# A change to a kernel

A Trainium2 kernel in raw Bass. Each change is traced through the code before it is run; then its result is given, and at the end why.

## The inputs

From the reference program:

~~~python
kernel_name = 'mk_adaln_d1_jaxref_r4_91c680'
~~~

The reference program's inputs, by name, type and shape:

~~~text
L0_attn_x: float32 [16, 512, 256]
L0_attn_Wq: float32 [512, 256]
L0_attn_Wkv_down: float32 [64, 256]
L0_attn_Wk_up: float32 [512, 64]
L0_attn_Wv_up: float32 [512, 64]
L0_attn_Wo: float32 [256, 512]
L0_ffn_Wr: float32 [256, 8]
L0_ffn_br: float32 [8]
L0_ffn_W1: float32 [8, 256, 1024]
L0_ffn_b1: float32 [8, 1024]
L0_ffn_W2: float32 [8, 1024, 256]
L0_ffn_b2: float32 [8, 256]
L0_ffn_gamma: float32 [256]
L0_ffn_beta: float32 [256]
L0_ffn_token_mask: int32 [4, 512]
L0_c: float32 [16, 256]
L0_wmod: float32 [256, 1536]
~~~

## The kernel

This version passes the check below. Parts that the changes do not touch are left out, as marked.

~~~python
import math
from contextlib import ExitStack
import concourse.bass as bass
from concourse import mybir
F32, F32R = mybir.dt.float32, mybir.dt.float32r
U32, I32 = mybir.dt.uint32, mybir.dt.int32
ALU, ACT, AX = mybir.AluOpType, mybir.ActivationFunctionType, mybir.AxisListType
P = 128
NB, T, D = 16, 512, 256
H, R = 8, 64
KC = D // P
TC = T // P
NT = NB * T
NCH = NT // P
E, F = 8, 1024
CAP = -(-NT * 5 // (E * 4))
BLK = 256
# ... lines 18 to 20 left out
class Stream:
    def __init__(self, sem, per, step, base):
        self.sem, self.per, self.step, self.base = sem, per, step, base
    def done(self, ins):
        ins.then_inc(self.sem, self.step)
    def wait(self, eng, b, k):
        value = b * (self.per * self.step) + (k + 1) * self.step + self.base
        if not isinstance(value, int) or value > self.base:
            eng.wait_ge(self.sem, value)
# ... lines 30 to 37 left out
        self.sem, self.parity = sem, parity
    def done(self, ins):
        ins.then_inc(self.sem, 16)
    def wait(self, eng, b):
        eng.wait_ge(self.sem, b * 8 + (16 - 8 * self.parity))
class Chain:
    def __init__(self, eng, sem):
        self.eng, self.sem, self.n = eng, sem, 0
# ... lines 46 to 49 left out
def hi_lo_matmul(eng, out, lhs, rhs, first=True, last=True):
    eng.matmul(out, lhs[0], rhs[0], start=first, stop=False)
    eng.matmul(out, lhs[0], rhs[1], start=False, stop=False)
    return eng.matmul(out, lhs[1], rhs[0], start=False, stop=last)
def build_program(nc, ap, out):
    top = ExitStack()
    with top:
        def sb(name, shape, dt=F32, ctx=top):
            return ctx.enter_context(nc.sbuf_tensor(name, shape, dt))
        def sem(name, ctx=top):
            return ctx.enter_context(nc.semaphore(name))
        PS = top.enter_context(nc.psum_tensor("PS", [P, 8, 512], F32))
        h2_dram = nc.dram_tensor("h2_rows", [NT + SPARES, D + E], F32).ap()
        acc_dram = nc.dram_tensor("acc_rows", [NT + SPARES, D], F32).ap()
        mod_dram = nc.dram_tensor("mod_rows", [NB, 5, D], F32).ap()
        m = dict(PS=PS, h2_dram=h2_dram, acc_dram=acc_dram, mod_dram=mod_dram)
        m["X1"] = sb("X1", [P, NCH, D])
        m["IDENT"] = sb("IDENT", [P, P])
        m["LOGITS"] = sb("LOGITS", [P, NCH, E])
        m["SAME"] = sb("SAME", [P, P])
        with ExitStack() as attn:
            def sba(name, shape, dt=F32):
                return sb(name, shape, dt, attn)
            for k, shape, dt in (
# ... lines 74 to 76 left out
                    ("EPSC", [P, 2 * TC], F32), ("HALF", [P, 2 * TC], F32), ("ONE5", [P, 2 * TC], F32), ("NEG1", [P, 2 * TC], F32),
                    ("WR", [P, KC, E], F32), ("BR", [P, E], F32),
                    ("SA", [P, KC, NB], F32), ("CA1", [P, KC, NB], F32),
                    ("K2", [P, 2, T], F32R), ("Q2", [P, H, T], F32R),
                    ("V1", [P, 2, TC, R], F32), ("ONE", [P, R], F32)):
# ... lines 82 to 99 stand in the diff
    PS, IDENT, X1, LOGITS = m["PS"], m["IDENT"], m["X1"], m["LOGITS"]
    AH, AL, DH, DL, GH, GL, WR, BR = (m[k] for k in ("AH", "AL", "DH", "DL", "GH", "GL", "WR", "BR"))
    x_rows = ap["L0_attn_x"].rearrange("b (c p) n -> p (b c) n", p=P)
    NHI, NLO = sb("NHI", [P, KC, T], F32R), sb("NLO", [P, KC, T], F32R)
    MODB = sb("MODB", [P, 4, D])
    K1, K2 = sb("K1", [P, 2, T], F32R), m["K2"]
    V1, ONE = m["V1"], m["ONE"]
    Q1, Q2 = sb("Q1", [P, H, T], F32R), m["Q2"]
    NMAX, MROW = sb("NMAX", [P, 2, 2 * TC]), sb("MROW", [2 * TC, P], F32R)
    PF, SF = sb("PF", [P, 2 * TC, T]), sb("SF", [P, 2, 2, T])
    SPAN = (NB - 4) * TC * D
    def late(offset, *shape, rows=P):
        size = math.prod(shape)
        assert offset + size <= SPAN
        flat = X1[0:rows, 4 * TC:NCH, :].rearrange("p c n -> p (c n)")[:, offset:offset + size]
        if len(shape) == 2:
            return flat.rearrange("p (j n) -> p j n", j=shape[0])
        return flat
    WQ, WK, WD = late(0, H, D, rows=R), late(2048, H, R, rows=R), late(2560, D, rows=R)
    C, SG, ST = late(2816, D, rows=NB), late(3072, D, rows=NB), late(3328, KC, NB)
    DIFF, DIFM = late(3360, P).bitcast(I32), late(3488, P).bitcast(I32)
    WM, WO, WV = late(3616, KC, 6 * D), late(6688, KC, H * R), late(7712, H // 2, R)
    WOT, GB, MR = late(8224, H // 2, D), late(9248, 2, D, rows=NB), late(9760, 5, D, rows=NB)
    MA = late(11040, 2, D, rows=NB)
    ZERO = MODB[:, :, :].rearrange("p j n -> p (j n)")[:, 0:D + E]
    silu_ps = PS[:, 0, 0:KC * NB].rearrange("p (k b) -> p k b", k=KC)
    modt_ps = PS[:, 1, 0:4 * NB].rearrange("p (j b) -> p j b", j=4)
# ... lines 127 to 135 left out
    XF, RDEN = sb("XF", [P, T]), sb("RDEN", [P, T // 32])
    XH, XL = sb("XH", [P, H // 2, T], F32R), sb("XL", [P, H // 2, T], F32R)
    XN1, H2 = sb("XN1", [P, TC, D]), sb("H2", [P, TC, D])
    LTF = sb("LTF", [P, T])
    YT = sb("YT", [P, 2, D])
    NF, H2T = sb("NF", [P, KC, T]), sb("H2T", [P, TC, KC, P])
# ... lines 142 to 146 left out
    def S(name, per, step=1, base=1):
        streams.append(Stream(sem(name), per, step, base))
        return streams[-1]
    s_st, s_mx = S("st", UNITS), S("mx", UNITS)
    s_pv, s_den, s_sum = S("pv", TC * (H // 2)), S("den", H // 2), S("sum", (TC - 1) * H)
    s_mt, s_q, s_proj, s_n1t, s_lat, s_vt, s_h2t, s_lg = (
        S("mt", H // 2), S("q", 4), S("proj", TC), S("n1t", KC), S("lat", 1), S("vt", 1), S("h2t", TC), S("lg", 1))
    s_exp, s_qhi, s_latc, s_v, s_nf = S("exp", UNITS), S("qhi", 16), S("latc", 3), S("vv", 1), S("nf", KC)
    s_xn1, s_xn2, s_h2c, s_xhi, s_mrow = S("xn1", TC), S("xn2", TC), S("h2c", TC), S("xhi", H // 2), S("mrow", H // 2)
    s_mred, s_x, s_qlo, s_nhi, s_klo = S("mred", UNITS), S("x", 4 * (H // 2)), S("qlo", 8), S("nhi", KC), S("klo", 1)
    s_y, s_x1, s_lgc = S("y", TC), S("x1", TC), S("lgc", 1)
    s_xlo = S("xlo", H // 2)
    NORM_OPS = 9
    s_stat = [S("stat1", 2 * TC), S("stat2", 2 * TC)]
    s_norm = S("norm", NORM_OPS)
    s_hmul, s_hadd, s_gbb, s_nlo = S("hmul", TC), S("hadd", TC), S("gbb", TC), S("nlo", KC)
    s_xin = m["s_xin"]
    s_modin = [PairStream(sem(f"modin{j}"), j) for j in range(2)]
    s_mdma, m["s_h2out"] = S("mdma", H // 2, 16), S("h2out", 2, 16)
# ... lines 166 to 197 left out
    FREED = {"mrow": (s_mrow, 1, 0), "proj": (s_y, 1, 0), "q": (s_qlo, 2, 1), "n1t": (s_nf, 1, 0), "lat": (s_klo, 1, 0),
# ... lines 199 to 202 left out
    def exists(b):
        return not isinstance(b, int) or 0 <= b < NB
    def job_bank(job):
        return PS[:, 6 + banks[job], :]
    def final(b):
        return isinstance(b, int) and b == NB - 1
# ... lines 209 to 212 left out
    def wait_job_bank(eng, b, job):
        at = ORDER.index(job) - 1
        while True:
# ... lines 216 to 219 left out
            if banks[kind, idx, off] == banks[job] and exists(bb):
                stream, each, last = FREED[kind]
                stream.wait(eng, bb, idx * each + last)
# ... lines 223 to 226 left out
    def batches(eng, body, first=3, looped=NB - 6):
        only = bass.OrderedEngineSet([eng.engine])
        for b in range(-2, first):
            body(b, b % 2)
        with nc.Fori(0, looped // 2, engines=only, hint_back_edge=True) as i:
            for j in range(2):
                body(i * 2 + (first + j), (first + j) % 2)
        for b in range(first + looped, NB + 2):
            body(b, b % 2)
    with nc.Block() as block:
        @block.sync
        def _(sp):
# ... lines 239 to 252 left out
            for j, name in enumerate(("L0_ffn_gamma", "L0_ffn_beta")):
                sp.dma_start(GB[:, j, :], ap[name].partition_broadcast(NB)).then_inc(s_gb, 16)
# ... lines 255 to 287 left out
        @block.gpsimd
        def _(pool):
            pool.memset(IDENT[:, :], 0.0).then_inc(s_id, 1)
            pool.wait_ge(s_id, 1)
            pool.affine_select(out=IDENT[:, :], in_=IDENT[:, :], compare_op=ALU.not_equal, fill=1.0, base=0,
# ... lines 293 to 302 left out
            def norm_scale(b):
# ... lines 304 to 306 left out
                cols, k, st = slice(0 if new else TC, 2 * TC if old else TC), scale_of(b), s_norm
                mean, var = MV[:, cols, 0], MV[:, cols, 1]
                v, y, t, nmr = (x[:, cols] for x in (NV, NY, NTMP, NB1))
                eps, half, one5, neg1 = (x[:, cols] for x in (EPSC, HALF, ONE5, NEG1))
# ... lines 311 to 347 left out
            def body(b, par):
                for n in range(UNITS):
# ... lines 350 to 358 left out
                    for job in [x for x in ORDER if x[0] == "n1t" and (at_slot(x) + LAG["n1t"]) % UNITS == n]:
                        idx, jb = job[1], b + job[2]
                        if exists(jb):
                            s_nhi.wait(pool, jb, idx)
                            s_q.wait(pool, jb - 1, 3)
                            s_nlo.done(pool.tensor_tensor(NLO[:, idx, :], NF[:, idx, :], NHI[:, idx, :].bitcast(F32),
                                                          ALU.subtract))
                    if n % 8 == (XH_AT + 1) % 8:
                        xb, p = unit(b, n - XH_AT - 1)
                        p = p // 8
                        if exists(xb) and not (final(xb) and p == H // 2 - 1):
                            s_xhi.wait(pool, xb, p)
                            s_proj.wait(pool, xb - 1, TC - 1)
                            s_xlo.done(pool.tensor_tensor(XL[:, p, :], XF[:, :], XH[:, p, :].bitcast(F32), ALU.subtract))
# ... lines 373 to 386 left out
            s_xn2.wait(pool, NB - 1, TC - 1)
            for c in range(TC):
                add_beta(NB - 1, c)
        @block.scalar
        def _(act):
# ... lines 392 to 394 left out
            for j in range(2):
                act.activation(DH[:, :, j * R:(j + 1) * R], wdt_ps, ACT.Copy).then_inc(s_aset, 1)
            act.activation(C[:, 0:1], C[:, 1:2], ACT.Exp)
            def body(b, par):
                for n in range(UNITS):
                    at = (b, n) if isinstance(b, int) else None
                    if at == (-1, 8):
                        act.wait_ge(s_pset, A_DONE)
                        for k in range(KC):
                            act.activation(AH[:, k, :], PS[:, 4 + k, :], ACT.Copy, scale=float(R) ** -0.5).then_inc(s_aset, 1)
                        act.wait_ge(s_dset, SA_DONE)
                    if at == (-1, 12):
                        act.wait_ge(s_pset, WOT_T)
                        for j in range(2):
                            act.activation(WOT[:, 2 * j:2 * j + 2, :], PS[:, 3 * j, :].rearrange("p (j n) -> p j n", j=2),
                                           ACT.Copy).then_inc(s_aset, 1)
                    if at == (-1, 13):
                        act.wait_ge(s_pset, G_DONE)
                        for j in range(2):
                            act.activation(GH[:, 2 * j:2 * j + 2, :], PS[:, 3 * j, :].rearrange("p (j n) -> p j n", j=2),
                                           ACT.Copy).then_inc(s_aset, 1)
                    if at == (-1, 26):
                        act.wait_ge(s_pset, MODS)
                        for j, raw in ((0, PS[0:NB, 1, 0:D]), (2, PS[0:NB, 1, D:2 * D]), (1, PS[0:NB, 0, 0:D]), (4, PS[0:NB, 0, D:2 * D])):
                            act.activation(MR[:, j, :], raw, ACT.Copy).then_inc(s_aset, 1)
# ... lines 420 to 424 left out
                    for job, odds in [(job, odds) for job in ORDER for odds, lag in ACTS.get(job[0], ()) if (at_slot(job) + lag) % UNITS == n]:
# ... lines 426 to 432 left out
                        if kind == "mrow":
                            s_mt.wait(act, jb, idx)
                            s_mdma.wait(act, jb, idx - 1)
                            s_mrow.done(act.activation(MROW[:, :], bank[0:2 * TC, 0:P], ACT.Copy))
                        elif kind == "q":
                            s_q.wait(act, jb, idx)
                            s_st.wait(act, jb - 1, 8 * idx + 7)
                            for odd in odds:
                                for half in range(2):
                                    s_qhi.done(act.activation(Q1[half * R:(half + 1) * R, 2 * idx + odd, :],
                                                              bank[odd * R:(odd + 1) * R, :], ACT.Copy))
                        elif kind == "lat":
                            s_lat.wait(act, jb, 0)
                            s_st.wait(act, jb - 2, UNITS - 1)
                            s_latc.done(act.activation(K1[0:R, jp, :], bank[0:R, :], ACT.Copy))
                            s_vt.wait(act, jb - 1, 0)
                            s_latc.done(act.activation(LTF[:, :], bank, ACT.Copy))
                            s_latc.wait(act, jb, 0)
                            s_latc.done(act.activation(K2[0:R, jp, :], K1[0:R, jp, :].bitcast(F32), ACT.Copy))
                        elif kind == "vt":
                            s_vt.wait(act, jb, 0)
                            s_pv.wait(act, jb - 2, TC * (H // 2) - 1)
                            s_v.done(act.activation(V1[:, jp, :, :],
                                                      bank.rearrange("p (c r) -> p c r", c=TC)[:, :, 0:R], ACT.Copy))
# ... lines 457 to 461 left out
                        elif kind == "h2t":
                            s_h2t.wait(act, jb, idx)
                            s_lg.wait(act, jb - 1, 0)
                            s_h2c.done(act.activation(H2T[:, idx, :, :], bank[:, 0:D].rearrange("p (k n) -> p k n", k=KC),
                                                      ACT.Copy))
                    for _, pb in due((OUT_AT,), b, n):
                        row = snap(act, pb * T)
# ... lines 469 to 471 left out
                        for dram in (m["h2_dram"], m["acc_dram"]):
                            rows = dram[bass.ds(row, T), 0:D].rearrange("(c p) n -> p c n", p=P)
# ... lines 474 to 485 left out
                    if n % 8 == XH_AT % 8:
                        xb, p = unit(b, n - XH_AT)
                        p = p // 8
                        if exists(xb):
                            s_x.wait(act, xb, 4 * p + 3)
                            s_proj.wait(act, xb - 1, TC - 1)
                            s_xhi.done(act.activation(XH[:, p, :], XF[:, :], ACT.Copy))
            batches(act, body)
        @block.vector
        def _(dve):
# ... lines 496 to 508 left out
            def normalise(b, n, place):
# ... lines 510 to 522 left out
                elif (part, place) == (1, 1):
                    s_x.wait(dve, xb, 4 * p + 1)
                    s_x.done(dve.transpose(XF[:, :], RDEN[:, :].unsqueeze(2).broadcast_to([P, T // 32, 32])))
# ... lines 526 to 529 left out
            def finish(b, n):
                p = H // 2 - 1
                if n + UNITS == XH_AT + 8 * p + 1:
                    s_xhi.wait(dve, b, p)
                    s_proj.wait(dve, b - 1, TC - 1)
                    s_xlo.done(dve.tensor_tensor(XL[:, p, :], XF[:, :], XH[:, p, :].bitcast(F32), ALU.subtract))
# ... lines 536 to 546 left out
            def low_keys():
                dve.wait_ge(s_aset, DH_DONE)
                for j in range(2):
                    chain(dve.tensor_tensor(DL[:, :, j * R:(j + 1) * R], wdt_ps, DH[:, :, j * R:(j + 1) * R].bitcast(F32), ALU.subtract))
            def low_queries():
                dve.wait_ge(s_aset, AH_DONE)
                for k in range(KC):
                    chain(dve.scalar_tensor_tensor(out=AL[:, k, :], in0=PS[:, 4 + k, :], scalar=float(R) ** -0.5,
                                                   in1=AH[:, k, :].bitcast(F32), op0=ALU.mult, op1=ALU.subtract))
            def low_outputs():
                dve.wait_ge(s_aset, GH_DONE)
                for j in range(2):
                    chain(dve.tensor_tensor(GL[:, 2 * j:2 * j + 2, :], PS[:, 3 * j, :].rearrange("p (j n) -> p j n", j=2),
                                            GH[:, 2 * j:2 * j + 2, :].bitcast(F32), ALU.subtract))
# ... lines 561 to 575 left out
            def body(b, par):
                pb, pp, nb = b - 1, 1 - par, b + 2
                for n in range(UNITS):
# ... lines 579 to 609 left out
                    for job in [x for x in ORDER if (at_slot(x) + LAG[x[0]]) % UNITS == n]:
# ... lines 611 to 616 left out
                        if kind == "q":
                            for odd in range(2):
                                s_qhi.wait(dve, jb, 4 * idx + 2 * odd + 1)
                                h = 2 * idx + odd
                                s_qlo.done(dve.tensor_tensor(Q2[0:R, h, :], bank[odd * R:(odd + 1) * R, :],
                                                             Q1[odd * R:(odd + 1) * R, h, :].bitcast(F32), ALU.subtract))
# ... lines 623 to 636 left out
                        elif kind == "lat":
                            s_latc.wait(dve, jb, 1)
                            s_klo.done(dve.tensor_tensor(K1[R:P, jp, :], bank[R:P, :], K1[0:R, jp, :].bitcast(F32), ALU.subtract))
# ... lines 640 to 657 left out
        @block.tensor
        def _(pe):
            def project(b, job, pairs):
                rows = slice(job[1] * P, (job[1] + 1) * P)
# ... lines 662 to 667 left out
            for k in range(KC):
                last = pe.transpose(silu_ps[:, k, :], SG[:, k * P:(k + 1) * P], IDENT[0:NB, 0:NB])
# ... lines 670 to 677 left out
            for k in range(KC):
                last = pe.transpose(wdt_ps[:, k, :], WD[:, k * P:(k + 1) * P], IDENT[0:R, 0:R])
# ... lines 680 to 684 left out
            def modulation(j):
                for k in range(KC):
                    last = pe.matmul(PS[0:NB, 1 - j, :], ST[:, k, :], WM[:, k, 2 * (j + 1) * D:2 * (j + 2) * D],
                                     start=(k == 0), stop=(k == KC - 1))
                return last
            def output_rows():
                pe.wait_ge(s_wo, 32)
                pe.wait_ge(s_dset, SA_DONE)
                for j in range(H // 2):
                    for k in range(KC):
                        last = pe.transpose(pair_ps(j)[:, k * P:(k + 1) * P], WO[:, k, j * P:(j + 1) * P], IDENT[:, :])
                last.then_inc(s_pset, 1)
            def value_outputs():
                pe.wait_ge(s_aset, WOT_DONE)
                for j in range(H // 2):
                    for odd in range(2):
                        rows = slice(odd * R, (odd + 1) * R)
                        last = pe.matmul(pair_ps(j)[rows, :], WV[rows, j, :], WOT[rows, j, :], start=True, stop=True)
                last.then_inc(s_pset, 1)
            def body(b, par):
                for n in range(UNITS):
# ... lines 706 to 733 left out
                    if exists(tb):
# ... lines 735 to 741 left out
                        keys = slice(c * P, (c + 1) * P)
# ... lines 743 to 752 left out
                    for job in JOBS.get(n, []):
# ... lines 754 to 760 left out
                        if kind == "mrow":
                            s_mred.wait(pe, jb, 8 * idx + 7)
                            s_mt.done(pe.transpose(bank[0:2 * TC, 0:P], NMAX[:, idx % 2, :], IDENT[:, :]))
                        elif kind == "q":
                            s_nhi.wait(pe, jb, KC - 1)
                            s_nlo.wait(pe, jb, KC - 1)
                            cols = slice(2 * idx * R, 2 * (idx + 1) * R)
                            for k in range(KC):
                                last = hi_lo_matmul(pe, bank, (AH[:, k, cols], AL[:, k, cols]),
# ... lines 770 to 778 left out
                        elif kind == "vt":
                            s_latc.wait(pe, jb, 2)
                            for c in range(TC):
                                last = pe.transpose(bank[:, c * P:(c + 1) * P], LTF[:, c * P:(c + 1) * P], IDENT[:, :])
                            s_vt.done(last)
                        elif kind == "n1t":
                            s_xn1.wait(pe, jb, TC - 1)
                            for c in range(TC):
                                last = pe.transpose(bank[:, c * P:(c + 1) * P], XN1[:, c, idx * P:(idx + 1) * P], IDENT[:, :])
# ... lines 788 to 792 left out
                        elif kind == "h2t":
# ... lines 794 to 797 left out
                            for k in range(KC):
                                last = pe.transpose(bank[:, k * P:(k + 1) * P], H2[:, idx, k * P:(k + 1) * P], IDENT[:, :])
# ... lines 800 to 845 left out
def route(nc, ap, m, sem, sb, block):
    PS, IDENT, LOGITS = m["PS"], m["IDENT"], m["LOGITS"]
    NS = NCH // TC
    BIG = 127 * P
    SLOTC = E * CAP // P
    NDIG, HALF_BITS, BASE, BY_DVE = 10, 15, 8, 4
    RING = 8
    STEPS = 2 * NCH // RING
    EQ, OH1, OH2, L2 = (sb(x, [P, NCH, E]) for x in ("EQ", "OH1", "OH2", "L2"))
    KEY = sb("KEY", [P, TC, NS, E])
# ... lines 856 to 862 stand in the diff
    CAND, CNTS, NEXTC = sb("CAND", [P, 2, BASE]), sb("CNTS", [P, BASE - 1]), sb("NEXTC", [P, BASE])
    PASS, DIG = sb("PASS", [P, BASE - 1]), sb("DIG", [P, 1])
    def weight(d):
        return float(BASE ** (NDIG // 2 - 1 - d % (NDIG // 2)) << (HALF_BITS if d < NDIG // 2 else 0))
    CNT = sb("CNT", [P, 8])
    ECOLI, ECOL = sb("ECOLI", [P, 1], I32), sb("ECOL", [P, 1])
    D1, D12 = sb("D1", [P, NCH]), sb("D12", [P, 2, NCH])
# ... lines 870 to 875 stand in the diff
    SPARE, LF, LM = sb("SPARE", [P, SLOTC]), sb("LF", [P, SLOTC]), sb("LM", [P, SLOTC])
    ZTOK = sb("ZTOK", [P, 2 * NCH])
    MID, AT_MID = NT // 2, 3.0 * NT / 4
    NBR, NBD = sb("NBR", [1, 6, E]), sb("NBD", [P, E])
    PICK, PICKS, TABLE = sb("PICK", [1, E, E]), sb("PICKS", [1, 3, E, E]), sb("TABLE", [1, 3 * E + 2])
# ... lines 881 to 888 left out
    cnt_ps, off_ps, tot_ps = PS[:, 1, 0:BASE - 1], PS[:, 2, 0:1], PS[:, 3, 0:1]
# ... lines 890 to 893 left out
    @block.gpsimd
    def _(pool):
# ... lines 896 to 913 left out
        link(pool.iota(COUNT[:, :], pattern=[[1, BASE]], base=0, channel_multiplier=0, allow_small_or_imprecise_dtypes=True))
# ... lines 915 to 918 left out
        link(pool.memset(NEED[:, 0:BY_DVE], float(CAP)))
        link(pool.memset(NEED[:, BY_DVE:], float(2 * CAP - NT)))
# ... lines 921 to 923 left out
        for half in range(2):
            rows = slice(NDIG // 2 * half, NDIG // 2 * (half + 1))
            link(pool.tensor_tensor(LEVEL[:, rows, :], LEVEL[:, rows, :],
                                    MID2[:, half:half + 1, :].broadcast_to([P, NDIG // 2, BASE]), ALU.add))
        link(pool.tensor_scalar(MOVE[:, :, :], LEVEL[:, :, :], -1.0, None, ALU.mult))
        for half in range(2):
            first, last = NDIG // 2 * half, NDIG // 2 * (half + 1) - 1
            link(pool.tensor_tensor(MOVE[:, first:last, :], MOVE[:, first:last, :], LEVEL[:, first + 1:last + 1, :], ALU.add))
# ... lines 932 to 945 left out
    @block.scalar
    def _(act):
        act.wait_ge(s_dd, 1)
        act.activation(EX[:, :], DEN[:, :], ACT.Exp).then_inc(s_exp, 1)
        for d in range(NDIG):
# ... lines 951 to 953 left out
            for j in range(BY_DVE + 1, BASE):
                act.activation(JUNK[j - 1][:, :], (LOW if d >= NDIG // 2 else HI)[:, :], ACT.Sign, bias=CAND[:, d % 2, j:j + 1],
                               accum_out=CNTS[:, j - 1:j]).then_inc(s_cnta, 1)
        tok = TOK1[:, :, :].rearrange("p j n -> p (j n)")
        with act.Fori(0, STEPS // 2) as i:
            for par in range(2):
                j = i * 2 + par
                act.wait_ge(s_oe, j + 1)
                for r in range(RPOOL, RING):
# ... lines 963 to 968 stand in the diff
        sp.dma_start(m["B2"][:, :, :], ap["L0_ffn_b2"].partition_broadcast(P)).then_inc(m["s_b"], 16)
        sp.dma_start(m["GBG"][:, :, :], m["mod_dram"][:, 4, :].partition_broadcast(P)).then_inc(m["s_gbg"], 16)
        sp.wait_ge(s_key, TC)
        rows = m["h2_dram"][0:NT, D:D + E].rearrange("(c q p) e -> q p c e", p=P, q=TC)
# ... lines 973 to 975 left out
        e = sp.value_load(m["INFO"][0:1, 0:1], min_val=0, max_val=E - 1)
        w1, w2 = weight_rows(ap)
        k_row, f_row = sp.snap(e * KC), sp.snap(e * (F // P))
        m["s_w1"].done(sp.dma_start(m["W1F"][:, :, :], w1[:, bass.ds(k_row, KC), :]))
        m["s_w2"].done(sp.dma_start(m["W2F"][:, :, :], w2[:, bass.ds(f_row, F // P), :]))
        sp.wait_ge(s_tab, 16 * TC)
    @block.tensor
    def _(pe):
        pe.wait_ge(s_key, TC)
        for q in range(TC):
            last = pe.transpose(kt_ps[:, q * P:(q + 1) * P], KEY[:, q, :, :].rearrange("p c e -> p (c e)"), IDENT[:, :])
        last.then_inc(s_kt, 1)
        for d in range(NDIG):
            pe.wait_ge(s_cnt, BY_DVE * (d + 1))
            pe.wait_ge(s_cnta, (BASE - 1 - BY_DVE) * (d + 1))
# ... lines 991 to 998 left out
        for q in range(TC):
            last = pe.transpose(dt_ps[:, q * P:(q + 1) * P], DST[:, q * P:(q + 1) * P], IDENT[:, :])
# ... lines 1001 to 1014 left out
    @block.vector
    def _(dve):
# ... lines 1017 to 1031 left out
        link(dve.tensor_tensor(DEN[:, :], M2[:, :], M1[:, :], ALU.subtract))
# ... lines 1033 to 1050 left out
        m["s_h2out"].wait(dve, NB - 1, 1)
        keys = kt_ps.bitcast(U32)
        link(dve.tensor_scalar(BITS[:, 0, :], keys, HALF_BITS, HALF_BITS, ALU.logical_shift_right, ALU.logical_shift_left))
        dve.tensor_copy(HI[:, :], BITS[:, 0, :].bitcast(I32)).then_inc(s_split, 1)
# ... lines 1055 to 1057 left out
        def digit(d):
            half, par, last = d // (NDIG // 2), d % 2, d % (NDIG // 2) == NDIG // 2 - 1
            dve.wait_ge(s_db, d + 1)
            for j in range(1, BY_DVE + 1):
                dve.tensor_scalar(JUNK[j - 1][:, :], (HI, LOW)[half][:, :], CAND[:, par, j:j + 1], None, ALU.is_ge, ALU.add,
                                  accum_out=CNTS[:, j - 1:j]).then_inc(s_cnt, 1)
            dve.tensor_tensor(NEXTC[:, :], CAND[:, par, :], MOVE[:, d, :], ALU.add).then_inc(s_ab, 1)
            if d == 0:
                link(dve.tensor_scalar(BITS[:, 1, :], keys, (1 << HALF_BITS) - 1, None, ALU.bitwise_and))
            if d == 1:
                dve.tensor_copy(LO[:, :], BITS[:, 1, :]).then_inc(s_split, 1)
# ... lines 1069 to 1081 left out
        dve.scalar_tensor_tensor(out=LOW[:, :], in0=HI[:, :], scalar=CAND[:, NDIG // 2 % 2, 0:1], in1=LO[:, :], op0=ALU.subtract,
# ... lines 1083 to 1094 left out
        link(dve.tensor_scalar(ECOL[:, :], ECOLI[:, :], float(CAP), float(-1 - BIG), ALU.mult, ALU.add))
        dve.wait_ge(s_sum, NDIG + 1)
        link(dve.tensor_scalar(CNT[:, 4:5], tot_ps, -1.0, float(CAP), ALU.mult, ALU.add))
        link(dve.tensor_tensor(CNT[:, 4:5], CNT[:, 4:5], off_ps, ALU.subtract))
# ... lines 1099 to 1109 left out
        for j in range(1, -(-CAP // BLK)):
            link(dve.scalar_tensor_tensor(out=CNT[:, 6:7], in0=tot_ps, scalar=float(j * BLK), in1=CNT[:, 6:7],
                                          op0=ALU.is_gt, op1=ALU.add))
        link(dve.tensor_scalar(NBD[:, :], IDENT[:, 0:E], CNT[:, 6:7], None, ALU.mult))
# ... lines 1114 to 1124 left out
        link(dve.tensor_tensor(cum, cum, nb, ALU.subtract))
        link(dve.tensor_tensor(cua, cua, act_, ALU.subtract))
# ... lines 1127 to 1134 left out
        link(dve.tensor_copy(m["INFO"][:, :], TABLE[:, :]))
# ... lines 1136 to 1149 left out
        with dve.Fori(0, STEPS // 2) as i:
            for par in range(2):
                j = i * 2 + par
                dve.wait_ge(s_mm, j + 1)
                dve.tensor_tensor(OE[:, par, :, :], IOT[:, 0:SLOTC].unsqueeze(1).broadcast_to([P, RING, SLOTC]),
                                  AF[:, bass.ds(j * RING, RING)].unsqueeze(2).broadcast_to([P, RING, SLOTC]),
                                  ALU.is_equal).then_inc(s_oe, 1)
# ... lines 1157 to 1162 stand in the diff
        link(dve.tensor_tensor(LF[:, :], LF[:, :], LM[:, :], ALU.add))
        dve.scalar_tensor_tensor(out=m["IDX"][:, :], in0=list_ps, scalar=float(MID - 1), in1=LF[:, :], op0=ALU.add,
                                 op1=ALU.add).then_inc(m["s_idx"], 1)
def expert_tiles(m, sem, sb):
    streams = []
    def S(name, per, step=1, base=1):
        streams.append(Stream(sem(name), per, step, base))
# ... lines 1170 to 1177 stand in the diff
    x["y"], x["gcopy"] = S("fy", BT, 1, 2 * BT + 1), S("fgcopy", 1)
    m["xs"], m["xstreams"], m["s_init"], m["s_idx"] = x, streams, sem("finit"), sem("fidx")
    for k in ("TOKN", "TOKG", "TOKP", "TOKS"):
        m[k] = sb(k, [P, BT], U32)
# ... lines 1182 to 1187 stand in the diff
        m["xs"]["sc"].done(pool.indirect_dma_start(out=m["acc_dram"], out_offset=off, in_=m["YS"][:, t, :], in_offset=None,
                                                   compute_op=ALU.add))
def first_scatter(pool, m):
    start(pool, m["xstreams"])
    s_init = m["s_init"]
    for k in ("TOKP", "TOKG", "TOKS", "TOKN"):
        pool.iota(m[k][:, :].bitcast(I32), pattern=[[P, BLK // P]], base=NT, channel_multiplier=1).then_inc(s_init, 1)
    pool.memset(m["YS"][:, :, :], 0.0).then_inc(s_init, 1)
    pool.memset(m["GATEp"][:, :], 0.0).then_inc(s_init, 1)
    pool.memset(m["NOUGHT"][:, :], 0).then_inc(s_init, 1)
    pool.wait_ge(s_init, 7)
    scatter(pool, m)
def experts(nc, ap, m, sem, sb, block):
    PS, IDENT, IDX, INFO = m["PS"], m["IDENT"], m["IDX"], m["INFO"]
    FC, BT = F // P, BLK // P
    MAXB, LEAD = CAP // BLK, 3
# ... lines 1204 to 1211 stand in the diff
    XTH, XTL = sb("XTH", [P, KC, BLK], F32R), sb("XTL", [P, KC, BLK], F32R)
    HF, HH, HL = sb("HF", [P, 4, BLK]), sb("HH", [P, 4, BLK], F32R), sb("HL", [P, 4, BLK], F32R)
    YB, GATES, NEXT = sb("YB", [P, BT, D]), sb("GATES", [P, BT]), sb("NEXT", [P, BT])
    HELD = sb("HELD", [P, 1])
    s_w1, s_w2, s_b = m["s_w1"], m["s_w2"], m["s_b"]
    s_w1h, s_w2h, s_w1l, s_w2l, s_gx, s_sc, s_tok = (m["xs"][x] for x in ("w1h", "w2h", "w1l", "w2l", "gx", "sc", "tok"))
    s_t, s_m1, s_m2, s_gate, s_yb, s_xh, s_xl = (m["xs"][x] for x in ("t", "m1", "m2", "gate", "yb", "xh", "xl"))
    s_gelu, s_hh, s_hl, s_y, s_gcopy = (m["xs"][x] for x in ("gelu", "hh", "hl", "y", "gcopy"))
# ... lines 1220 to 1226 left out
    def actives(eng):
        return eng.value_load(INFO[0:1, 3 * E:3 * E + 1], min_val=1, max_val=E)
    def each(eng, first, middle, last):
        with eng.Fori(0, actives(eng)) as a:
            e = eng.value_load(INFO[0:1, bass.ds(a, 1)], min_val=0, max_val=E - 1)
            more = eng.value_load(INFO[0:1, bass.ds(a + E, 1)], min_val=1, max_val=MAXB - 1)
            g0 = eng.value_load(INFO[0:1, bass.ds(a + 2 * E, 1)], min_val=0, max_val=E * MAXB)
            if first is not None:
                first(e, a, g0)
            with eng.Fori(0, more) as k:
                middle(e, a, g0 + k, k)
            last(e, a, g0 + more, more)
    @block.sync
# ... lines 1240 to 1249 stand in the diff
    @block.gpsimd
    def _(pool):
        def gate(j):
            return pool.tensor_tensor(GATE[:, j:j + 1], GATE[:, GATES_USED:], GATE[:, GATES_USED:], ALU.add)
        def shift(g):
            s_sc.wait(pool, g, BT - 1)
# ... lines 1256 to 1261 left out
        def block(e, a, g, k):
            s_t.wait(pool, g, -1)
            s_gate.wait(pool, g, -1)
            s_tok.wait(pool, g, -1)
            gate(0)
            s_tok.done(pool.tensor_copy(TOKN[:, :], IDX[:, bass.ds(e * (CAP // P) + k * BT, BT)]))
            s_tok.wait(pool, g, 0)
            gate(1)
            for t in range(BT):
                off = bass.IndirectOffsetOnAxis(ap=TOKN[:, t:t + 1], axis=0)
                pool.indirect_dma_start(out=XG[:, t, :], out_offset=None, in_=m["h2_dram"], in_offset=off).then_inc(s_gx.sem, 16)
            shift(g)
            s_y.wait(pool, g, -BT - 1)
            gate(4)
# ... lines 1276 to 1283 stand in the diff
            s_tok.wait(pool, g, -1)
            s_tok.done(gate(5))
            s_tok.wait(pool, g, 0)
            shift(g)
            s_y.wait(pool, g, -BT - 1)
            gate(3)
# ... lines 1290 to 1303 stand in the diff
                s_m1.wait(act, g, f)
                s_hl.wait(act, g, f - 4)
                s_gelu.done(act.activation(HF[:, f % 4, :], h_bank(f), ACT.Gelu, bias=B1[:, bass.ds(e * FC + f, 1)]))
# ... lines 1307 to 1317 stand in the diff
            s_t.wait(dve, g, 0)
            s_m1.wait(dve, g, -1)
            for c in range(KC):
                s_xh.done(dve.tensor_copy(XTH[:, c, :], xt[:, c, :]))
                s_xh.wait(dve, g, c)
                s_xl.done(dve.tensor_tensor(XTL[:, c, :], xt[:, c, :], XTH[:, c, :].bitcast(F32), ALU.subtract))
        def next_gates(e, g):
            s_gx.wait(dve, g, 0)
            s_gcopy.wait(dve, g, -1)
# ... lines 1327 to 1336 stand in the diff
            for f in range(FC):
                s_gelu.wait(dve, g, f)
                s_m2.wait(dve, g, f - 4)
                s_hh.done(dve.tensor_copy(HH[:, f % 4, :], HF[:, f % 4, :]))
                s_hh.wait(dve, g, f)
                s_hl.done(dve.tensor_tensor(HL[:, f % 4, :], HF[:, f % 4, :], HH[:, f % 4, :].bitcast(F32), ALU.subtract))
                if f == 2:
                    s_gate.wait(dve, g, 0)
                    s_y.wait(dve, g, -1)
                    s_gcopy.done(dve.tensor_copy(GATES[:, :], NEXT[:, :]))
                    b2 = B2[:, bass.ds(e, 1), :].rearrange("p a n -> p (a n)")
                    s_gcopy.wait(dve, g, 0)
                    for t in range(BT):
                        s_yb.done(dve.tensor_scalar(YB[:, t, :], b2, GATES[:, t:t + 1], None, ALU.mult))
                if f == 5 and more:
# ... lines 1352 to 1357 stand in the diff
            for t in range(BT):
                s_y.done(dve.scalar_tensor_tensor(out=YS[:, t, :], in0=y_bank(t), scalar=GATES[:, t:t + 1], in1=YB[:, t, :],
                                                  op0=ALU.mult, op1=ALU.add))
        dve.wait_ge(s_b, 32)
        each(dve, expert, lambda e, a, g, k: block(e, a, g, True), lambda e, a, g, k: block(e, a, g, False))
    @block.tensor
    def _(pe):
        def transposes(g):
            s_gx.wait(pe, g, 0)
            s_xl.wait(pe, g, -1)
            for c in range(KC):
                for t in range(BT):
                    last = pe.transpose(xt_bank[:, c * BLK + t * P:c * BLK + (t + 1) * P], XG[:, t, c * P:(c + 1) * P], IDENT[:, :])
            s_t.done(last)
        def mm1(g, f):
            s_gelu.wait(pe, g, f - 4)
            cols = slice(f * P, (f + 1) * P)
            for c in range(KC):
                if f == 0:
                    s_xl.wait(pe, g, c)
                last = hi_lo_matmul(pe, h_bank(f), (W1H[:, c, cols], W1L[:, c, cols]),
                                    (XTH[:, c, :], XTL[:, c, :]), c == 0, c == KC - 1)
            s_m1.done(last)
        def mm2(a, g, f):
# ... lines 1382 to 1385 left out
            for t in range(BT):
                rows = slice(t * P, (t + 1) * P)
                last = hi_lo_matmul(pe, y_bank(t), (HH[:, f % 4, rows], HL[:, f % 4, rows]),
                                    (W2H[:, f, :], W2L[:, f, :]), f == 0, f == FC - 1)
            s_m2.done(last)
        def expert(e, a, g):
            transposes(g)
            s_w1l.wait(pe, a, 0)
            for f in range(LEAD):
# ... lines 1395 to 1400 stand in the diff
                mm2(a, g, f - LEAD)
            for f in range(FC - LEAD, FC):
                mm2(a, g, f)
            if more:
                for f in range(LEAD):
                    mm1(g + 1, f)
        pe.wait_ge(s_b, 32)
        pe.transpose(xt_bank[:, 0:E * FC], B1R[:, :], IDENT[0:E * FC, 0:E * FC]).then_inc(s_b1t, 1)
        pe.wait_ge(s_b1, 1)
        each(pe, expert, lambda e, a, g, k: block(e, a, g, True), lambda e, a, g, k: block(e, a, g, False))
def last_norm(nc, out, m, sem, sb, block):
    X1, PS, GBG, s_gbg = m["X1"], m["PS"], m["GBG"], m["s_gbg"]
    GROUPS = (2, 4, 4, 4, 2)
    FIRST = [sum(GROUPS[:j]) * TC for j in range(len(GROUPS) + 1)]
    STEPS, VAR_DONE, PAIRS, BANKS = 10, 6, NCH // 2, 8
    A = sb("A", [P, NCH, D])
    S6 = sb("S6", [P, NCH, 6])
    VAR, DEL, SUM, Y, TMP, NMR = (sb(x, [P, NCH]) for x in ("VAR", "DELt", "SUMt", "Yr", "TMP", "NMR"))
    GATE, HALF = sb("GATEt", [P, NB]), sb("HALFt", [P, NCH])
    s_half = sem("thalf")
    s_in, s_first = [sem(f"tin{b}") for b in range(NB)], [sem(f"tfirst{c}") for c in range(TC)]
    s_pow, s_gate, s_stat, s_step, s_xn, s_mul, s_add, s_out = (sem(x) for x in ("tpow", "tgate", "tstat", "tstep", "txn", "tmul", "tadd", "tout"))
    acc_rows = m["acc_dram"][0:NT, :].rearrange("(c p) n -> p c n", p=P)
    out_rows = out.rearrange("b (c p) n -> p (b c) n", p=P)
    def batch(tile, b):
        return tile[:, b * TC:(b + 1) * TC, :]
    def pair_bank(q):
        return PS[:, q % BANKS, :]
# ... lines 1429 to 1434 stand in the diff
        for b in range(1, NB):
            sp.dma_start(batch(A, b), batch(acc_rows, b)).then_inc(s_in[b], 16)
        for b in range(NB):
            sp.wait_ge(s_add, 2 * b + 2)
            sp.dma_start(batch(out_rows, b), batch(X1, b)).then_inc(s_out, 16)
        sp.wait_ge(s_out, 16 * NB)
    @block.vector
    def _(dve):
# ... lines 1443 to 1450 left out
        def step(j, k):
            cols = slice(FIRST[j], FIRST[j + 1])
            v, d, t, y, s, nmr = (x[:, cols] for x in (VAR, DEL, TMP, Y, SUM, NMR))
            mean_e, m2_e, mean_o, m2_o = (S6[:, cols, i] for i in (1, 2, 4, 5))
# ... lines 1455 to 1457 left out
            elif k == 1:
                dve.tensor_tensor(d, mean_e, mean_o, ALU.subtract).then_inc(s_step, 1)
# ... lines 1460 to 1482 left out
        def scale(q):
            dve.wait_ge(s_xn, 2 * q + 2)
            dve.tensor_tensor(A[:, 2 * q:2 * q + 2, :], pair_bank(q).rearrange("p (c n) -> p c n", c=2),
                              GBG[:, 2 * q // TC:2 * q // TC + 1, :].broadcast_to([P, 2, D]), ALU.mult).then_inc(s_mul, 1)
        dve.wait_ge(s_gbg, 16)
# ... lines 1488 to 1508 left out
    @block.scalar
# ... lines 1510 to 1517 left out
    @block.gpsimd
    def _(pool):
        pool.memset(HALF[:, :], -0.5).then_inc(s_half, 1)
        pool.wait_ge(s_half, 1)
        def power(j):
            cols = slice(FIRST[j], FIRST[j + 1])
            pool.wait_ge(s_step, STEPS * j + VAR_DONE)
            pool.tensor_tensor(Y[:, cols], VAR[:, cols], HALF[:, cols], ALU.pow).then_inc(s_pow, 1)
# ... lines 1526 to 1533 left out
def kernel(**inputs):
# ... lines 1535 to 1539 left out
    for name, value in inputs.items():
        arrays[f"in_{name}"] = np.ascontiguousarray(value)
        aps[name] = nc.dram_tensor(f"in_{name}", arrays[f"in_{name}"].shape, mybir.dt.from_np(arrays[f"in_{name}"].dtype),
                                   kind="ExternalInput").ap()
    out = nc.dram_tensor("out_x", (NB, T, D), F32, kind="ExternalOutput").ap()
    build_program(nc, aps, out)
    return run(nc, [arrays], core_ids=[0]).results[0]["out_x"]
~~~

## The check

Each version is built for the chip and then run in the instruction-level simulator with its race detector on. The run must end, and the outputs must be finite and agree with the reference within bounds. A version can fail by a data race, a semaphore race, a deadlock, NaN or inf, wrong values, a read of memory that it has not written, or a refusal by the build. The simulator fills memory that was never written with NaN and refuses most reads of bytes that still belong to an earlier tile.

## Change 1, to the kernel above

~~~diff
--- before.py
+++ after.py
@@ -82,18 +82,21 @@
                 m[k] = sba(k, shape, dt)
             m["s_xin"] = [PairStream(sem(f"xin{j}"), j) for j in range(2)]
             attention(nc, ap, m, sem, sba)
-        m["IDX"] = sb("IDX", [P, E * CAP // P], U32)
+        m["GBG"], m["s_gbg"] = sb("GBG", [P, NB, D]), sem("tgbg")
         m["INFO"] = sb("INFO", [1, 3 * E + 2], I32)
-        m["W1F"], m["W2F"] = sb("W1F", [P, KC, F]), sb("W2F", [P, F // P, D])
-        m["B1R"], m["B2"] = sb("B1R", [E * F // P, P]), sb("B2", [P, E, D])
-        m["GBG"], m["s_gbg"] = sb("GBG", [P, NB, D]), sem("tgbg")
         m["s_w1"], m["s_w2"], m["s_b"] = Stream(sem("fw1"), 1, 16, 0), Stream(sem("fw2"), 1, 16, 0), sem("fb")
-        expert_tiles(m, sem, sb)
         with nc.Block() as block:
-            with ExitStack() as tiles:
-                route(nc, ap, m, sem, lambda name, shape, dt=F32: sb(name, shape, dt, tiles), block)
-            with ExitStack() as tiles:
-                experts(nc, ap, m, sem, lambda name, shape, dt=F32: sb(name, shape, dt, tiles), block)
+            with ExitStack() as kept:
+                def sbk(name, shape, dt=F32):
+                    return sb(name, shape, dt, kept)
+                m["IDX"] = sbk("IDX", [P, E * CAP // P], U32)
+                m["W1F"], m["W2F"] = sbk("W1F", [P, KC, F]), sbk("W2F", [P, F // P, D])
+                m["B1R"], m["B2"] = sbk("B1R", [E * F // P, P]), sbk("B2", [P, E, D])
+                expert_tiles(m, sem, sbk)
+                with ExitStack() as tiles:
+                    route(nc, ap, m, sem, lambda name, shape, dt=F32: sb(name, shape, dt, tiles), block)
+                with ExitStack() as tiles:
+                    experts(nc, ap, m, sem, lambda name, shape, dt=F32: sb(name, shape, dt, tiles), block)
             with ExitStack() as tiles:
                 last_norm(nc, out, m, sem, lambda name, shape, dt=F32: sb(name, shape, dt, tiles), block)
 def attention(nc, ap, m, sem, sb):
@@ -856,7 +859,6 @@
     M1, M2, I1, I2, EX, W1, W2, DEN = (sb(x, [P, NCH]) for x in ("M1", "M2", "I1", "I2", "EX", "W1", "W2", "DENr"))
     RANK8 = sb("RANK8", [P, E])
     HI, LO, LOW, GT, EQT, SEL, SCAN, DST, ZT = (sb(x, [P, T]) for x in ("HI", "LO", "LOW", "GT", "EQT", "SEL", "SCAN", "DST", "ZT"))
-    BITS, JUNK = sb("BITS", [P, 2, T], U32), [sb(f"JUNK{j}", [P, T]) for j in range(BASE - 1)]
     SAME, LOWER, ONES, DIFF = m["SAME"], sb("LOWER", [P, P]), sb("ONES", [P, P]), sb("DIFFr", [P, P], I32)
     LEVEL, STEP, MOVE = (sb(x, [P, NDIG, BASE]) for x in ("LEVEL", "STEP", "MOVE"))
     SIGN, COUNT, MID2, NEED = sb("SIGN", [P, BASE]), sb("COUNT", [P, BASE]), sb("MID2", [P, 2, BASE]), sb("NEED", [P, BASE - 1])
@@ -870,6 +872,9 @@
     DI, AI, BI = (sb(x, [P, 2 * NCH], U32) for x in ("DI", "AI", "BI"))
     AF, BF = sb("AF", [P, 2 * NCH]), sb("BF", [P, 2 * NCH])
     TOK1, IOT = sb("TOK1", [P, 2, NCH]), sb("IOT", [P, P])
+    with ExitStack() as digits:
+        BITS = digits.enter_context(nc.sbuf_tensor("BITS", [P, 2, T], U32))
+        JUNK = [digits.enter_context(nc.sbuf_tensor(f"JUNK{j}", [P, T], F32)) for j in range(BASE - 1)]
     OB, OE, OA = sb("OB", [P, 2, RING, P], F32R), sb("OE", [P, 2, RING, SLOTC]), sb("OA", [P, 2, RING, SLOTC], F32R)
     RPOOL = 5
     ZP = sb("ZP", [P, P])
@@ -963,6 +968,8 @@
                     act.activation(OA[:, par, r, :], OE[:, par, r, :], ACT.Copy,
                                    scale=tok[:, bass.ds(j * RING + r, 1)]).then_inc(s_oact, 1)
         m["s_h2out"].wait(act, NB - 1, 1)
+        high_weights_1(act, m, 0)
+        high_weights_2(act, m, 0)
     @block.sync
     def _(sp):
         sp.dma_start(m["B1R"][:, :], ap["L0_ffn_b1"].rearrange("e (f p) -> (e f) p", p=P)).then_inc(m["s_b"], 16)
@@ -1157,6 +1164,7 @@
                 dve.tensor_tensor(OB[:, par, :, :], IOT[:, :].unsqueeze(1).broadcast_to([P, RING, P]),
                                   BF[:, bass.ds(j * RING, RING)].unsqueeze(2).broadcast_to([P, RING, P]),
                                   ALU.is_equal).then_inc(s_ob, 1)
+        low_weights_1(dve, m, 0, 0)
         dve.wait_ge(s_list, 1)
         link(dve.scalar_tensor_tensor(out=LF[:, :], in0=list_ps, scalar=0.0, in1=SPARE[:, :], op0=ALU.is_equal, op1=ALU.mult))
         link(dve.tensor_scalar(LM[:, :], list_ps, AT_MID, -AT_MID, ALU.is_equal, ALU.mult))
@@ -1170,8 +1178,10 @@
         return streams[-1]
     FC, BT = F // P, BLK // P
     x = {}
-    for k in ("w1h", "w2h", "w1l", "w2l"):
-        x[k] = S("f" + k, 1)
+    for k, per in (("w1h", 2), ("w2h", 1), ("w1l", 2), ("w2l", 1)):
+        x[k] = S("f" + k, per)
+    for k, shape in (("W1H", [P, KC, F]), ("W1L", [P, KC, F]), ("W2H", [P, FC, D]), ("W2L", [P, FC, D])):
+        m[k] = sb(k, shape, F32R)
     x["gx"], x["sc"], x["tok"] = S("fgx", 1, 16 * BT, 0), S("fsc", BT, 16, 0), S("ftok", 4)
     x["t"], x["m1"], x["m2"], x["gate"], x["yb"] = S("ft", 1), S("fm1", FC), S("fm2", FC, 1, 4), S("fgate", 1), S("fyb", BT)
     x["xh"], x["xl"], x["gelu"], x["hh"], x["hl"] = S("fxh", KC), S("fxl", KC), S("fgelu", FC, 1, 4), S("fhh", FC), S("fhl", FC, 1, 4)
@@ -1182,6 +1192,20 @@
     m["DUMMY"] = sb("DUMMY", [P, 2])
     m["NOUGHT"] = sb("NOUGHT", [P, BT], U32)
     m["YS"], m["GATEp"] = sb("YS", [P, BT, D]), sb("GATEp", [P, 7])
+def half_of_inner(j):
+    return slice(j * (F // 2), (j + 1) * (F // 2))
+def high_weights_1(act, m, a):
+    m["s_w1"].wait(act, a, 0)
+    for j in range(2):
+        cols = half_of_inner(j)
+        m["xs"]["w1h"].done(act.activation(m["W1H"][:, :, cols], m["W1F"][:, :, cols], ACT.Copy))
+def high_weights_2(act, m, a):
+    m["s_w2"].wait(act, a, 0)
+    m["xs"]["w2h"].done(act.activation(m["W2H"][:, :, :], m["W2F"][:, :, :], ACT.Copy))
+def low_weights_1(dve, m, a, j):
+    cols = half_of_inner(j)
+    m["xs"]["w1h"].wait(dve, a, j)
+    m["xs"]["w1l"].done(dve.tensor_tensor(m["W1L"][:, :, cols], m["W1F"][:, :, cols], m["W1H"][:, :, cols].bitcast(F32), ALU.subtract))
 def scatter(pool, m):
     for t in range(BLK // P):
         off = bass.IndirectOffsetOnAxis(ap=m["TOKS"][:, t:t + 1], axis=0)
@@ -1204,8 +1228,7 @@
     GATES_USED = 6
     assert CAP % BLK == 0
     W1F, W2F, B1R, B2 = (m[x] for x in ("W1F", "W2F", "B1R", "B2"))
-    W1H, W1L = sb("W1H", [P, KC, F], F32R), sb("W1L", [P, KC, F], F32R)
-    W2H, W2L = sb("W2H", [P, FC, D], F32R), sb("W2L", [P, FC, D], F32R)
+    W1H, W1L, W2H, W2L = (m[x] for x in ("W1H", "W1L", "W2H", "W2L"))
     B1, DUMMY = sb("B1", [P, E * FC]), m["DUMMY"]
     XG = sb("XG", [P, BT, D + E])
     TOKN, TOKG, TOKP, TOKS, NOUGHT, YS, GATE = (m[x] for x in ("TOKN", "TOKG", "TOKP", "TOKS", "NOUGHT", "YS", "GATEp"))
@@ -1240,10 +1263,11 @@
     def _(sp):
         w1, w2 = weight_rows(ap)
         nact = actives(sp)
+        sp.wait_ge(s_gx.sem, 16 * BT)
         with sp.Fori(0, nact) as a:
             e = sp.value_load(INFO[0:1, bass.ds(a + 1, 1)], min_val=0, max_val=E - 1)
             k_row, f_row = sp.snap(e * KC), sp.snap(e * FC)
-            s_w1l.wait(sp, a, 0)
+            s_w1l.wait(sp, a, 1)
             s_w1.done(sp.dma_start(W1F[:, :, :], w1[:, bass.ds(k_row, KC), :]))
             s_w2l.wait(sp, a, 0)
             s_w2.done(sp.dma_start(W2F[:, :, :], w2[:, bass.ds(f_row, FC), :]))
@@ -1276,8 +1300,9 @@
             scatter(pool, m)
         pool.wait_ge(m["s_tab"], 16 * TC)
         m["s_h2out"].wait(pool, NB - 1, 1)
-        pool.wait_ge(m["s_idx"], 1)
-        each(pool, None, block, block)
+        def first(e, a, g):
+            pool.wait_ge(m["s_idx"], 1)
+        each(pool, first, block, block)
         total = pool.value_load(INFO[0:1, 3 * E + 1:3 * E + 2], min_val=2, max_val=E * MAXB)
         for late in range(2):
             g = total + late
@@ -1290,14 +1315,6 @@
             scatter(pool, m)
     @block.scalar
     def _(act):
-        def expert(e, a, g):
-            act.activation(DUMMY[:, 0:1], IDENT[:, 0:1], ACT.Copy)
-            s_w1.wait(act, a, 0)
-            s_m1.wait(act, g, -1)
-            s_w1h.done(act.activation(W1H[:, :, :], W1F[:, :, :], ACT.Copy))
-            s_w2.wait(act, a, 0)
-            s_m2.wait(act, g, -1)
-            s_w2h.done(act.activation(W2H[:, :, :], W2F[:, :, :], ACT.Copy))
         def block(e, a, g, k):
             act.activation(DUMMY[:, 1:2], IDENT[:, 0:1], ACT.Gelu)
             for f in range(FC):
@@ -1307,11 +1324,13 @@
         act.wait_ge(s_b1t, 1)
         act.activation(B1[:, :], xt_bank[:, 0:E * FC], ACT.Copy).then_inc(s_b1, 1)
         act.wait_ge(s_b1, 1)
-        each(act, expert, block, block)
-        nact = actives(act)
-        s_w1.wait(act, nact, 0)
-        s_w2.wait(act, nact, 0)
-        act.activation(DUMMY[:, 0:1], IDENT[:, 0:1], ACT.Copy)
+        def last(e, a, g, k):
+            block(e, a, g, k)
+            high_weights_1(act, m, a + 1)
+            s_m2.wait(act, g, FC - 1)
+            act.activation(DUMMY[:, 0:1], IDENT[:, 0:1], ACT.Copy)
+            high_weights_2(act, m, a + 1)
+        each(act, None, block, last)
     @block.vector
     def _(dve):
         def split_tokens(g):
@@ -1327,10 +1346,9 @@
             dve.memset(HELD[:, :], 0.0)
             s_gate.done(dve.tensor_copy(NEXT[:, :].unsqueeze(2), XG[:, :, bass.ds(e + D, 1)]))
         def expert(e, a, g):
-            s_w1h.wait(dve, a, 0)
-            s_w1l.done(dve.tensor_tensor(W1L[:, :, :], W1F[:, :, :], W1H[:, :, :].bitcast(F32), ALU.subtract))
             next_gates(e, g)
             split_tokens(g)
+            low_weights_1(dve, m, a, 1)
             s_w2h.wait(dve, a, 0)
             s_w2l.done(dve.tensor_tensor(W2L[:, :, :], W2F[:, :, :], W2H[:, :, :].bitcast(F32), ALU.subtract))
         def block(e, a, g, more):
@@ -1352,6 +1370,8 @@
                     next_gates(e, g + 1)
             if more:
                 split_tokens(g + 1)
+            else:
+                low_weights_1(dve, m, a + 1, 0)
             s_sc.wait(dve, g + 2, BT - 1)
             s_m2.wait(dve, g, FC - 1)
             s_yb.wait(dve, g, BT - 1)
@@ -1395,6 +1415,8 @@
                 mm1(g, f)
         def block(e, a, g, more):
             for f in range(LEAD, FC):
+                if f == FC // 2:
+                    s_w1l.wait(pe, a, 1)
                 mm1(g, f)
                 if f == 4 and more:
                     transposes(g + 1)
@@ -1429,6 +1451,8 @@
     @block.sync
     def _(sp):
         total = sp.value_load(m["INFO"][0:1, 3 * E + 1:3 * E + 2], min_val=2, max_val=E * CAP // BLK)
+        nact = sp.value_load(m["INFO"][0:1, 3 * E:3 * E + 1], min_val=1, max_val=E)
+        m["xs"]["w2h"].wait(sp, nact, 0)
         m["xs"]["sc"].wait(sp, total + 2, BLK // P - 1)
         for c in range(TC):
             sp.dma_start(A[:, c:c + 1, :], acc_rows[:, c:c + 1, :]).then_inc(s_first[c], 16)
~~~

### Trace

1. Hunks in order.
   - Hunk 1: GBG and INFO stay outer. IDX, W1F, W2F, B1R, B2 and the expert tiles move to a `kept` stack, freed before `last_norm`.
   - Hunks 2 and 3: BITS and JUNK0..6 go in a `digits` stack that closes before OB, OE, OA are allocated.
   - Hunk 4: ACT in `route` splits the first expert's W1 and W2 high parts.
   - Hunk 5: DVE in `route` makes W1L half 0.
   - Hunks 6 and 7: w1h and w1l get `per` 2, the four split tiles join the kept tiles, helpers are added.
   - Hunks 8 and 9: `experts` takes tiles from `m`; SP waits for the first gather and for `s_w1l (a,1)`.
   - Hunk 10: the pool's `s_idx` wait moves inside `each`.
   - Hunks 11 to 14: ACT splits `a+1` after each last block; DVE does half 1 in `expert` and half 0 of `a+1` in the last block; PE waits for half 1 at f=4.
   - Hunk 15: SP waits for w2h(nact) before loading A.

2. Space in `route`. Outer: X1 64 KiB, GBG 16, LOGITS 2, IDENT and SAME 1, about 83 KiB. Kept: IDX 320 B, W1F and W2F 16 KiB, B1R 0.5, B2 8, split tiles 32, YS 2, about 59 KiB. Printed route tiles: EQ..L2 8, KEY 2, M1.. 2, HI..ZT 18, the OB group 18, the rest near 10. The sum is about 200 KiB against roughly 208 KiB usable. It fits with more than 5 KiB spare.

3. Does OB/OE/OA fit over BITS/JUNK, and in what order? CAP=1280, SLOTC=80. BITS is 4096 B and JUNK 7*2048=14336 B, 18432 in all. OB 8192 + OE 5120 + OA 5120 = 18432. OE's tail and OA lie on JUNK4..6, written by ACT for j=5..7. PE waits `s_cnta` at 3*(d+1) for every digit, and DVE waits `s_sum` at NDIG+1 before the counting that precedes the OE loop. ACT and pool write OA only after `s_oe`. `BITS[:, 1, :]` is last read by the copy at d == 1, also on DVE. Printed accesses are ordered; left-out uses cannot be judged.

4. w1h/w1l counts, base 1, per 2. ACT in route does two: w1h = 3. DVE waits (0,0), value 2, and does w1l = 2. PE for a=0 waits (0,0) = 2. DVE's `expert` waits w1h (0,1) = 3 and makes w1l = 3. PE at f=4 waits 3. SP waits 2a+3 = 3, then loads W1F. For a=1, half 0 makes w1l = 4, half 1 makes 5, and SP waits 5. These match. PE columns: f=3 covers 384..511, half 0; f=4 begins at 512, where the new wait stands. A middle block's `mm1(g+1, 0..2)` stays in half 0, and f=4 is already covered.

5. Can w1h be incremented before its base? `start(pool, m["xstreams"])` gives the bases, and ACT in route no longer has the `s_m1` wait in front of it. If base 1 arrived unordered with ACT's two increments, DVE's wait for 2 could be met by other increments. ACT reaches the split only after `s_oe` for all steps. Those depend on DVE, on `s_mm` from PE, and, with `RPOOL = 5` of 8 rows not ACT's, apparently on the pool's share of earlier steps. A `start` before the pool's row loop is therefore ordered. The call of `first_scatter` is left out; no printed line puts it late. This stays an open risk, not a finding.

6. Overwriting W1H while PE reads it. ACT's `last` runs `block`, whose f=7 waits `s_m1 (g,7)`, so all mm1 of expert a are complete before `high_weights_1(a+1)`. DVE's half-1 read of the old W1H precedes w1l(a,1), then SP's load, then `s_w1 (a+1)`, on which ACT waits. DVE overwrites W1L half 0 only after w1h(a+1,0), behind that same mm1 wait. For W2H, `s_m2.wait(act, g, FC - 1)` closes PE's reads, and w2l(a) followed by SP's load closes DVE's.

7. Is there a cycle? DVE in the last block waits w1h(a+1,0) before its y operations. ACT needs gelu 0..7, whose hl inputs DVE has already produced, plus `s_w1 (a+1)`. SP needs w1l(a,1), made in `expert`, and also the first gather. The pool's gather needs IDX, written by DVE after `low_weights_1(0,0)`, which needs only the route-phase W1F load. SP issued that load earlier, so the gather wait does not loop back. ACT's m2 wait needs hl, also done. In the next expert, split_tokens needs PE's transposes, and PE reaches them before any w1l wait. No cycle appears.

8. Pool reads INFO before `s_idx`. Who orders it? DVE copies INFO before its OE loop, and `s_oe` increments follow. The pool's rows of OA need OE, whose wait is in left-out lines; ACT's equivalent, `act.wait_ge(s_oe, j + 1)`, is printed. IDX itself is read only in `block`, after `first` waits on `s_idx`.

9. Experts tiles now start over EQ, OH1 and so on. XG is gathered after `s_idx`, DVE's last route instruction. B1 (256 B over EQ) is written by ACT after `s_b1t`, from a PE transpose queued behind route's final matmuls, which follow the OE loop. The printed lines show no late user of EQ.

10. `last_norm`: A takes 65536 B over kept tiles, B1, XG, XTH and the start of XTL. SP waits w2h(nact,0) = nact+2. The base 1 and ACT's 1+nact increments make that, which agrees. By ACT's order both W1H halves are done too, and `s_w1`/`s_w2 (nact)` show the last prefetches landed. DVE's extra W1L half 0 stands before the final y operations, and the scatter depends on those. sc: (total+3)*32 equals the first scatter, total blocks and two late ones. PE reads precede y. This closes the whole region.

11. The pool's `memset(HALF)` has no wait of its own. HALF sits near offset 68672 from the kept base, inside HF (about 66.8 to 70.9 thousand). The pool's late pass g=total+1 waits y at 2(total+1)+3 = 2*total+5, exactly all blocks plus base 5. HF's last reads come before those y operations. Ordered.

12. GBG is loaded in route and stays outer. Operand kinds are the previous ones: ACT Copy into F32R and DVE subtract in SBUF, with 3-D column slices that keep dim 0 as partitions.

13. Weighing: the riskiest new access is A's DMA over W1F, W2F, W1L and W2H, closed by `m["xs"]["w2h"].wait(sp, nact, 0)` with the sc wait. The remaining doubt is where the stream bases are set relative to ACT's early w1h increments. The forecast is a pass, with a semaphore race the next likeliest result.

Verdict before the run: it passes the check (chance of passing: 77 in 100).

### Result

The version failed with a data race.

~~~text
RaceCondition: Single-core race (core 0)
WRITE(A) without proper synchronization with prior op READ(GATEp) which is Pool instruction #1041, but this WRITE is only synchronized with Pool instructions through #1040. The current op is SDMA packets on HWDGE queue of SP (qSPDynamicHW) engines 0,1,2,3,4,5,6,7,8,9,10,11,12,13,14,15 (#143 on engine 0).
Prior Instruction I-11389 :  PL TensorTensor wait:S[fy]>=R[Pool_tmp_11386] out=[dt.float32@GATEp_set+3:[[7, 128], [1, 1]]] in=[dt.float32@GATEp_set+6:[[7, 128], [1, 1]], dt.float32@GATEp_set+6:[[7, 128], [1, 1]]] op=AluOpType.add 
Current Instruction I-12490 :  SP DMACopy out=[dt.float32@A_set+14336:[[16384, 128], [256, 4], [1, 256]]] in=[dt.float32@acc_rows_set+1835008:[[256, 128], [32768, 4], [1, 256]]] queue=qSPDynamicHW mode=Copy oob_is_err=True cce_op=AluOpType.bypass single_packet=False ant_dge_precooked=True  update:S[tin14]+=16
~~~

## Trying a fix

READ(GATEp) is Pool #1041, the `gate(3)` of the pass `g = total + 1`: in at column 6, out at column 3, waiting on fy. The current op is SP's load of A for b=14 (tin14); 14336 elements put it at bytes 57344 to 61439 of A. Hunk 1 moved GATEp to `kept`, near byte 60 thousand, under A. `gate(3)` increments nothing. The scatter behind it on the queue raises sc, but issuing a DMA does not show that an earlier Pool compute instruction has completed, so SP knows Pool only through #1040. SP needs a completion at or after #1041. `memset(HALF)` is a later Pool instruction and increments `s_half`; SP can wait on that, which covers the write of column 3 too and leaves GATEp in `kept`.

~~~diff
--- before.py
+++ after.py
@@ -1455,4 +1455,5 @@
         m["xs"]["w2h"].wait(sp, nact, 0)
         m["xs"]["sc"].wait(sp, total + 2, BLK // P - 1)
+        sp.wait_ge(s_half, 1)
         for c in range(TC):
             sp.dma_start(A[:, c:c + 1, :], acc_rows[:, c:c + 1, :]).then_inc(s_first[c], 16)
~~~

The memset follows `gate(3)` in Pool order, so its increment shows that the gate's read and write are over before any load of A. It needs nothing from SP's loads, hence no cycle; `s_half` is raised once, to the 1 that SP awaits, and no tile moves. Batches before 14 already passed over the other kept tiles. Left to test are batch 15 over B1, XG, XTH and part of XTL, and last_norm's small tiles over HF, which fy and w2h should order. Chance of passing: 86 in 100.

The patched version passed the check.

The pass bears out the cause. The patched version was not run on a chip. The patch cures the fault, keeping the change whole; SP's loads of A now also wait for the memset. An increment on the last `gate(3)`, awaited by SP, would also do. The forecast's "Batches before 14 already passed over the other kept tiles" is false: TOK*, DUMMY, NOUGHT, YS and W2L's end lie under batch 14. So does B1, not under 15.

## Why change 1 failed

The Trainium skill's GPSIMD page bears on the case: completion gates whatever waits on the instruction's semaphore and does not hold back the next Pool instruction, and each core goes on separately. The old kernel allocated `expert_tiles` with the outer `sb`, so A never overlapped its tiles.

On a chip a late write of column 3 could corrupt A. The scatters' latency makes that unlikely, yet no printed rule excludes it; not run.

The trace in hindsight. Step 10 went wrong. It listed A's 65536 bytes as lying "over kept tiles, B1, XG, XTH and the start of XTL", then checked the weights and the scatters and ended "This closes the whole region". GATEp was never named. The step assumed that the `sc` count covers all earlier Pool work, which takes issue order for completion.

Step 11 followed the same late pass and asked only about HF under HALF. The memset that it looked at is the instruction whose increment the patched version uses. Step 13 took the weights as the riskiest tiles under A, for which the w2h and `sc` waits do hold, and was wrong to leave the stream bases as the only remaining doubt.

Step 1 miscounts the hunks, without effect on the verdict: the diff has sixteen, the ACT, DVE and PE changes in `experts` are hunks 11 to 15, and SP's w2h wait in `last_norm` is hunk 16. Step 5's doubt about the stream bases is not a shown fault; the patched version leaves that order unchanged and passed in the simulator.

To carry over. When tiles move into a scope whose bytes a later phase reuses, list every moved tile and find, for its last access on each engine, a completion increment that the new writer waits for: its own, or that of a later instruction whose completion shows that the access is over, as the memset's does here. A DMA semaphore does not vouch for a Pool compute instruction issued just before that DMA without an increment.
